# A change to a kernel

A Trainium2 kernel in Tile for eight cores. Each change is traced through the code before it is run; then its result is given, and at the end why.

## The inputs

From the reference program:

~~~python
kernel_name = 'mk_decoder_preln_d1_seqx_r4_ddf99a'
~~~

The reference program's inputs, by name, type and shape, before any split over the cores:

~~~text
x: bfloat16 [16, 256, 256]
ctx_1024: bfloat16 [16, 256, 256]
L0_attn_w_qkv: bfloat16 [256, 768]
L0_attn_w_out: bfloat16 [256, 256]
L0_xattn_igate_kernel: bfloat16 [768, 4]
L0_xattn_igate_bias: bfloat16 [4]
L0_xattn_fgate_kernel: bfloat16 [768, 4]
L0_xattn_fgate_bias: bfloat16 [4]
L0_xattn_outnorm_scale: bfloat16 [256]
L0_ffn_centroids: bfloat16 [16, 256]
L0_ffn_expert_biases: bfloat16 [16]
L0_ffn_Wr: bfloat16 [16, 256, 256]
L0_ffn_br: bfloat16 [16, 256]
L0_ffn_Ws: bfloat16 [2, 256, 256]
L0_ffn_bs: bfloat16 [2, 256]
~~~

## The kernel

This version passes the check below. Parts that the changes do not touch are left out, as marked.

~~~python
import ml_dtypes
import numpy as np
import concourse.bass as bass
import concourse.tile as tile
from concourse import mybir
F32 = mybir.dt.float32
BF16 = mybir.dt.bfloat16
ALU = mybir.AluOpType
ACT = mybir.ActivationFunctionType
AX = mybir.AxisListType
P = 128
BIG = 1.0e30
WARM_S = 0
def input_shard_spec():
    core = ("core_a", "core_b", "hbm")
    return {
        "x": (core, None, None),
        "ctx_1024": (core, None, None),
        "L0_ffn_Wr": (core, None, None),
    }
def _tables():
    inv = (1.0 / np.float32(10000.0) ** (np.arange(0, 16, 2, dtype=np.float32) / np.float32(16))).astype(np.float32)
    freqs = np.outer(np.arange(256, dtype=np.float32), inv).astype(np.float32)
    ct = np.repeat(np.cos(freqs), 2, axis=1)
    st = np.repeat(np.sin(freqs), 2, axis=1)
    st[:, 0::2] *= -1.0
    cs = np.tile(np.concatenate([ct.T, st.T], axis=0), (4, 1))
    i = np.arange(128)
# ... lines 29 to 42 left out
def kernel(tc, ins, outs):
# ... lines 44 to 51 left out
    V, S, G, T = nc.vector, nc.scalar, nc.gpsimd, nc.tensor
# ... lines 53 to 57 left out
    with tc.sbuf_pool(name="cst", bufs=1) as C, tc.sbuf_pool(name="wk", bufs=2) as WP, tc.psum_pool(name="ps", bufs=4) as PS:
        fixed = {}
        def view(ap, shape):
            n = int(np.prod(shape[1:]))
            ap = ap[0 : shape[0], 0:n]
            if len(shape) == 3:
                ap = ap.rearrange("p (a f) -> p a f", a=shape[1])
            if len(shape) == 4:
                ap = ap.rearrange("p (a b f) -> p a b f", a=shape[1], b=shape[2])
            return ap
        class W:
            @staticmethod
            def tile(shape, dt, name, tag, bufs=2):
                if fixed:
                    name, tag, bufs = name + "_f", tag + "_f", min(bufs, 2)
                return WP.tile(shape, dt, name=name, tag=tag, bufs=bufs)
        class FB:
            @staticmethod
            def tile(shape, dt, name, tag, bufs):
                return view(fixed[name], shape)
        def tr_tile(shape, dt=BF16):
            if fixed:
                return view(fixed["tr"], shape)
            return PS.tile(shape, dt, name="tr", tag="g", bufs=4)
        def mm_tile(shape, name="mm"):
            if fixed:
                return view(fixed[name], shape)
            return PS.tile(shape, F32, name=name, tag="g", bufs=4)
        with tc.block(schedule_with_timeline_sim=True):
            x_sb = C.tile([P, 4, 256], BF16, name="x_sb")
            xv = x.rearrange("b (t p) d -> p (b t) d", p=P)
            nc.sync.dma_start(out=x_sb[:, 0:2, :], in_=xv[:, 0:2, :])
            wq_sb = C.tile([P, 2, 768], BF16, name="wq_sb")
            nc.scalar.dma_start(out=wq_sb[:], in_=wqkv.rearrange("(c p) n -> p c n", p=P))
            ca = C.tile([P, 256], BF16, name="ca")
            nc.sync.dma_start(out=ca[:], in_=d_ca[:])
            S.preload_act_table_set("natural_log_exp_and_others")
            cst = C.tile([P, 256], F32, name="cst")
            nc.sync.dma_start(out=cst[:], in_=d_cs[:])
            nc.sync.dma_start(out=x_sb[:, 2:4, :], in_=xv[:, 2:4, :])
            wr_sb = C.tile([P, 2, 2, 256], BF16, name="wr_sb")
            nc.sync.dma_start(out=wr_sb[:], in_=Wr.rearrange("e (c p) d -> p e c d", p=P))
            ctx_sb = C.tile([P, 4, 256], BF16, name="ctx_sb")
            nc.sync.dma_start(out=ctx_sb[:], in_=ctx.rearrange("b (t p) d -> p (b t) d", p=P))
            cb = C.tile([P, 900], BF16, name="cb")
            nc.sync.dma_start(out=cb[:], in_=d_cb[:])
            wo_sb = C.tile([P, 2, 256], BF16, name="wo_sb")
            nc.sync.dma_start(out=wo_sb[:], in_=wout.rearrange("(c p) n -> p c n", p=P))
            nid4 = C.tile([4, 4], F32, name="nid4")
            nc.sync.dma_start(out=nid4[:], in_=d_nid[:])
            wg_sb = C.tile([P, 6, 2, 4], BF16, name="wg_sb")
            nc.sync.dma_start(out=wg_sb[:, :, 0, :], in_=wfg.rearrange("(c p) n -> p c n", p=P))
            nc.sync.dma_start(out=wg_sb[:, :, 1, :], in_=wig.rearrange("(c p) n -> p c n", p=P))
            gbrow = C.tile([1, 8], BF16, name="gbrow")
            nc.sync.dma_start(out=gbrow[:, 0:4], in_=bfg.rearrange("(o h) -> o h", o=1))
            nc.sync.dma_start(out=gbrow[:, 4:8], in_=big_.rearrange("(o h) -> o h", o=1))
            osc_row = C.tile([1, 256], BF16, name="osc_row")
            nc.sync.dma_start(out=osc_row[:], in_=osc.rearrange("(o d) -> o d", o=1))
            ws_sb = C.tile([P, 2, 2, 256], BF16, name="ws_sb")
            nc.sync.dma_start(out=ws_sb[:], in_=Ws.rearrange("e (c p) d -> p e c d", p=P))
            cen_sb = C.tile([16, 256], BF16, name="cen_sb")
            nc.sync.dma_start(out=cen_sb[:], in_=cen[:, :])
            eb_sb = C.tile([1, 16], BF16, name="eb_sb")
            nc.sync.dma_start(out=eb_sb[:], in_=eb.rearrange("(o e) -> o e", o=1))
            brs = C.tile([P, 256], BF16, name="brs")
# ... lines 123 to 130 left out
            eps = C.tile([P, 1], F32, name="eps")
            V.memset(eps[:], 1e-5)
            one_c = C.tile([P, 1], F32, name="one_c")
            V.memset(one_c[:], 1.0)
            ones_row = C.tile([1, 256], BF16, name="ones_row")
            G.memset(ones_row[:], 1.0)
            onesf = C.tile([4, 256], F32, name="onesf")
            G.memset(onesf[:], 1.0)
            vaug = C.tile([P, 2, 4, 2, 4, 17], BF16, name="vaug")
            G.memset(vaug[:].rearrange("p b g i h d -> p (b g i h) d")[:, :, 16:17], 1.0)
            vc = C.tile([P, 4, 4, 64], BF16, name="vc")
            ones_col = C.tile([P, 1], BF16, name="ones_col")
            V.memset(ones_col[:], 1.0)
            mrs = []
            for b in range(2):
                mr = C.tile([P, 256], BF16, name=f"mr{b}")
                G.memset(mr[:].bitcast(F32), 0.0)
                mrs.append(mr)
            gb2 = C.tile([1, 2, 8], BF16, name="gb2")
            junk = C.tile([P, 512], BF16, name="junk")
            V.memset(junk[:].bitcast(F32), 0.0)
            def warm(n, cols=512):
                pw = mm_tile([P, 512])
                for _ in range(n):
                    T.matmul(pw[:, 0:cols], lhsT=junk[:, 0:128], rhs=junk[:, 0:cols], start=True, stop=True)
            g4s = []
            for t in range(4):
                g4 = C.tile([P, 128], BF16, name=f"g4{t}")
# ... lines 159 to 162 left out
            for t in range(4):
                m = C.tile([P, 8], F32, name=f"m2f{t}")
                G.memset(m[:], 3.0e38)
                m2f.append(m)
            def rstd_of(src_tiles, n, tag):
                mv = W.tile([P, n, 2], F32, name=f"mv{tag}", tag=f"mv{tag}")
                sts = []
                for s in src_tiles:
                    st = W.tile([P, 6], F32, name="bnst", tag="bnst", bufs=4)
                    V.bn_stats(out=st[:], in_=s)
                    sts.append(st)
                for i, st in enumerate(sts):
                    V.bn_aggr(out=mv[:, i, :], in_=st[:])
                ln = W.tile([P, n], F32, name=f"ln{tag}", tag=f"ln{tag}")
                S.activation(out=ln[:], in_=mv[:, :, 1], func=ACT.Ln, bias=eps[:])
                rs = W.tile([P, n], F32, name=f"rs{tag}", tag=f"rs{tag}")
                S.activation(out=rs[:], in_=ln[:], func=ACT.Exp, scale=-0.5)
                return mv, rs
            wrt_my = C.tile([P, 2, 2, 256], BF16, name="wrt_my")
            wrt = C.tile([P, 8, 1024], BF16, name="wrt")
            def wprep(e):
                pt = tr_tile([P, 2, 256])
                for dc in range(2):
                    for oc in range(2):
                        T.transpose(pt[:, dc, oc * 128 : oc * 128 + 128], wr_sb[:, e, oc, dc * 128 : dc * 128 + 128], ident)
                V.tensor_copy(out=wrt_my[:, e, :, :], in_=pt[:])
                if e == 0:
                    return
                with tc.collective(replica_groups=[list(range(8))], shared_outs=[wrt[:]], sems=1) as cc:
                    (recv,) = cc.sems
                    inc = cc.remote_dma_broadcast_einops(
                        wrt[:], wrt_my[:].rearrange("p e c o -> p (e c o)"), remote_sem=recv, repeat="R p f -> S p R f"
                    )
                    cc.wait_inc(recv, inc, acquire=[wrt[:]])
            wpad = C.tile([P, 2, 32, 32], BF16, name="wpad")
            wqh = wq_sb[:, :, 0:512].rearrange("p c (h d) -> p c h d", d=16)
            def pad_weights(hs, copy):
                copy(out=wpad[:, :, hs, 0:16], in_=wqh[:, :, hs, :])
                for r in range(2):
                    copy(out=wpad[:, :, hs, 16 + r : 32 : 2], in_=wqh[:, :, hs, 1 - r : 16 : 2])
            xnT = C.tile([P, 2, 512], BF16, name="xnT")
            kT = C.tile([P, 2, 4, 256], BF16, name="kT")
            qT1 = C.tile([P, 2, 4, 256], BF16, name="qT1")
            x1 = C.tile([P, 4, 256], F32, name="x1")
            x2 = C.tile([P, 4, 256], F32, name="x2")
            oscb = C.tile([P, 256], BF16, name="oscb")
            ebb = C.tile([P, 16], BF16, name="ebb")
            ctxT = C.tile([P, 2, 512], BF16, name="ctxT")
            wsT = C.tile([P, 2, 256], BF16, name="wsT")
            cenT = C.tile([P, 2, 16], BF16, name="cenT")
            wg8 = C.tile([P, 4, 8], BF16, name="wg8")
            def front_stats(b):
                return rstd_of([x_sb[:, t, :] for t in (2 * b, 2 * b + 1)], 2, "a")
            def normed(src, b, mv_rs):
                mv, rs = mv_rs
                xns = []
                for i in range(2):
                    xn = W.tile([P, 256], BF16, name="xn", tag="xn", bufs=4)
                    V.tensor_scalar(out=xn[:], in0=src[:, 2 * b + i, :], scalar1=mv[:, i, 0:1], scalar2=rs[:, i : i + 1], op0=ALU.subtract, op1=ALU.mult)
                    xns.append(xn)
                return xns
            def front_tr(b, xns, copy):
                pt = tr_tile([P, 2, 256])
                for i in range(2):
                    for c in range(2):
                        T.transpose(pt[:, c, i * 128 : i * 128 + 128], xns[i][:, c * 128 : c * 128 + 128], ident)
                copy(out=xnT[:, :, b * 256 : b * 256 + 256], in_=pt[:])
            qcss = [C.tile([P, 4, 256], BF16, name=f"qcs{b}") for b in range(2)]
            def front_qk(b, g2, side):
                csb = cst[:].unsqueeze(1).to_broadcast([P, 2, 256])
                gs = slice(2 * g2, 2 * g2 + 2)
                hb, dst = ((0, qcss[b][:, gs, :]), (16, kT[:, b, gs, :]))[side]
                pp = mm_tile([P, 2, 256])
                for k in range(2):
                    h0 = hb + 8 * g2 + 4 * k
                    for c in range(2):
                        T.matmul(
                            pp[:, k, :],
                            lhsT=wpad[:, c, h0 : h0 + 4, :].rearrange("p h d -> p (h d)"),
                            rhs=xnT[:, c, b * 256 : b * 256 + 256],
                            start=c == 0,
                            stop=c == 1,
                        )
                V.tensor_tensor(out=dst, in0=pp[:], in1=csb, op=ALU.mult)
            def front_perm(b, g2, copy):
                pr = mm_tile([P, 2, 256])
                for k in range(2):
                    T.matmul(pr[:, k, :], lhsT=perm, rhs=qcss[b][:, 2 * g2 + k, :], start=True, stop=True)
                copy(out=qT1[:, b, 2 * g2 : 2 * g2 + 2, :], in_=pr[:])
            def front_v(b):
                pv = mm_tile([P, 2, 256])
                for i in range(2):
                    t = 2 * b + i
                    for c in range(2):
                        T.matmul(pv[:, i, :], lhsT=xnT[:, c, t * 128 : t * 128 + 128], rhs=wq_sb[:, c, 512:768], start=c == 0, stop=c == 1)
                for i in range(2):
                    S.copy(out=vaug[:, b, :, i, :, 0:16], in_=pv[:, i, :].rearrange("p (g h d) -> p g h d", g=4, h=4))
            def scores(PA, b, s_):
                g, jp = divmod(s_, 2)
                ps = PA.tile([P, 2, 512], F32, name="sc", tag="sc", bufs=2)
                for jj in range(WARM_S):
                    T.matmul(ps[:, jj, 384:512], lhsT=junk[:, 0:128], rhs=junk[:, 0:128], start=True, stop=True)
                for jj in range(2):
                    j = 2 * jp + jj
                    r = slice(32 * j, 32 * j + 32)
                    T.matmul(ps[:, jj, 0:256], lhsT=kT[r, b, g, 0:128], rhs=qT1[r, b, g, :], start=True, stop=True)
                    T.matmul(ps[:, jj, 256:384], lhsT=kT[r, b, g, 128:256], rhs=qT1[r, b, g, 128:256], start=True, stop=True)
                return ps
            def probs(ps):
                pT = W.tile([P, 2, 512], BF16, name="pT", tag="pT", bufs=4)
                S.activation(out=pT[:, :, 0:384], in_=ps[:, :, 0:384], func=ACT.Exp, scale=0.25)
                dg = pT[:].rearrange("p j (a m) -> p j a m", a=2)[:, :, :, 0:128]
                G.affine_select(out=dg, in_=dg, pattern=[[0, 2], [0, 2], [1, 128]], compare_op=ALU.is_ge, fill=0.0, base=0, channel_multiplier=-1)
                return pT
            ria = C.tile([P, 2, 2, 16], F32, name="ria")
            on = C.tile([P, 2, 2, 2, 2, 64], BF16, name="on")
# ... lines 279 to 301 left out
            def out_tr(b, i, copy):
                pt = tr_tile([P, 2, 128])
                for c in range(2):
                    T.transpose(pt[:, c, :], on[:, b, c, i].rearrange("p g f -> p (g f)"), ident)
                oTs[b, i] = W.tile([P, 2, 128], BF16, name="oT", tag="oT", bufs=4)
                copy(out=oTs[b, i][:], in_=pt[:])
            def out_proj(b, i):
                t = 2 * b + i
                pa = mm_tile([P, 256])
                for c in range(2):
                    T.matmul(pa[:], lhsT=oTs[b, i][:, c, :], rhs=wo_sb[:, c, :], start=c == 0, stop=c == 1)
                V.tensor_tensor(out=x1[:, t, :], in0=pa[:], in1=x_sb[:, t, :], op=ALU.add)
            def redo(b):
                kf = kT[:].rearrange("p b g t -> p (b g t)")
                qf = qT1[:].rearrange("p b g t -> p (b g t)")
                vf = vaug[:].rearrange("p b g i h d -> p (b g i h d)")
                onr = W.tile([P, 2, 2, 2, 64], BF16, name="onr", tag="onr", bufs=1)
                of = onr[:].rearrange("p c g i f -> p (c g i f)")
                with tc.For_i(0, 4, 1) as ig:
                    qc = W.tile([P, 256], BF16, name="qc", tag="qc", bufs=1)
                    V.tensor_copy(out=qc[:], in_=qf[:, bass.ds(ig * 256 + b * 1024, 256)])
                    kc = W.tile([P, 256], BF16, name="kc", tag="kc", bufs=1)
                    V.tensor_copy(out=kc[:], in_=kf[:, bass.ds(ig * 256 + b * 1024, 256)])
                    va = W.tile([P, 2, 4, 17], BF16, name="va", tag="va", bufs=1)
                    V.tensor_copy(out=va[:].rearrange("p i h d -> p (i h d)"), in_=vf[:, bass.ds(ig * 136 + b * 544, 136)])
                    bk = mm_tile([P, 512])
                    oacc = bk[:, 256:392].rearrange("p (i h d) -> p i h d", i=2, h=4)
                    for h in range(4):
                        r = slice(32 * h, 32 * h + 32)
                        sn = W.tile([P, 512], F32, name="sn", tag="sn", bufs=1)
                        T.matmul(bk[:, 0:128], lhsT=qc[r, 0:128], rhs=kc[r, 0:128], start=True, stop=True)
                        V.tensor_copy(out=sn[:, 0:128], in_=bk[:, 0:128])
                        T.matmul(bk[:, 0:256], lhsT=qc[r, 128:256], rhs=kc[r, :], start=True, stop=True)
                        V.tensor_copy(out=sn[:, 128:384], in_=bk[:, 0:256])
                        dg = sn[:].rearrange("p (a m) -> p a m", a=2)[:, :, 0:128]
                        G.affine_select(out=dg, in_=dg, pattern=[[0, 2], [-1, 128]], compare_op=ALU.is_ge, fill=-BIG, base=0, channel_multiplier=1)
                        nm = W.tile([P, 2], F32, name="nmr", tag="nmr", bufs=1)
                        V.tensor_reduce(out=nm[:, 0:1], in_=sn[:, 0:128], axis=AX.X, op=ALU.max, negate=True)
                        V.tensor_reduce(out=nm[:, 1:2], in_=sn[:, 128:384], axis=AX.X, op=ALU.max, negate=True)
                        V.tensor_scalar(out=nm[:], in0=nm[:], scalar1=0.25, scalar2=None, op0=ALU.mult)
                        pb = W.tile([P, 384], BF16, name="pb", tag="pb", bufs=1)
                        S.activation(out=pb[:, 0:128], in_=sn[:, 0:128], func=ACT.Exp, scale=0.25, bias=nm[:, 0:1])
                        S.activation(out=pb[:, 128:384], in_=sn[:, 128:384], func=ACT.Exp, scale=0.25, bias=nm[:, 1:2])
                        pt = tr_tile([P, 384])
                        for k in range(3):
                            T.transpose(pt[:, 128 * k : 128 * k + 128], pb[:, 128 * k : 128 * k + 128], ident)
                        pT = W.tile([P, 384], BF16, name="pTr", tag="pTr", bufs=1)
                        V.tensor_copy(out=pT[:], in_=pt[:])
                        v0, v1 = va[:, 0, h, :], va[:, 1, h, :]
                        T.matmul(oacc[:, 0, h, :], lhsT=pT[:, 0:128], rhs=v0, start=True, stop=True)
                        T.matmul(oacc[:, 1, h, :], lhsT=pT[:, 128:256], rhs=v0, start=True, stop=False)
                        T.matmul(oacc[:, 1, h, :], lhsT=pT[:, 256:384], rhs=v1, start=False, stop=True)
                    ov = oacc.rearrange("p i h d -> p (i h) d")
                    ri = W.tile([P, 8], F32, name="rir", tag="rir", bufs=1)
                    V.reciprocal(out=ri[:], in_=ov[:, :, 16])
                    V.tensor_tensor(
                        out=of[:, bass.ds(ig * 128, 128)].rearrange("p (h d) -> p h d", d=16),
                        in0=ov[:, :, 0:16],
                        in1=ri[:].unsqueeze(2).to_broadcast([P, 8, 16]),
                        op=ALU.mult,
                    )
                for c in range(2):
                    V.tensor_copy(out=on[:, b, c], in_=onr[:, c].rearrange("p g i f -> p i g f"))
                for i in range(2):
                    out_tr(b, i, V.tensor_copy)
                    out_proj(b, i)
                mlstm_tr(b, normed(x1, b, mlstm_stats(b)))
            def redo_if_unsafe(PB, fl, cms):
                flag = nc.values_load(fl[0:1, 0:1], skip_runtime_bounds_check_because="the flag is a comparison result, 0 or 1")
                fast = {k: gt[k, 1] for k in ("at", "et")}
                kept_gt, kept_cvs = dict(gt), dict(cvs)
                with tc.If(flag != 0, preferred_fallthrough_block=False):
                    hs = [PB.tile([P, 512], F32, name=f"fb{k}", tag="h", bufs=4) for k in range(3)]
                    mm = PS.tile([P, 512], F32, name="mm", tag="g", bufs=4)
                    tr = PS.tile([P, 512], BF16, name="tr", tag="g", bufs=4)
                    fixed.update(mm=mm, tr=tr, pf=hs[0], pk=hs[0], pd=hs[0], prow=hs[1], cv=hs[1], pcs=hs[2])
                    for b in range(2):
                        redo(b)
                        gates_ctx(FB, b)
                        gates_q(b)
                        gates_cs(b)
                        gates_e(b)
                        for h in range(4):
                            qk_raw(FB, b, h, V.tensor_copy)
                        for h in range(4):
                            cm = decay(FB, b, h)
                            if b == 0:
                                values(b, h, cm)
                            else:
                                V.tensor_copy(out=cms[b, h][:], in_=cm[:])
                        if b == 0:
                            mlstm_out(b)
                        else:
                            for k, dst in fast.items():
                                V.tensor_copy(out=dst[:], in_=gt[k, b][:])
                    fixed.clear()
                gt.update(kept_gt)
                cvs.update(kept_cvs)
            def unsafe_flag():
                mx = W.tile([P, 2], BF16, name="mx", tag="mx")
                rr = ria[:].rearrange("p b c h -> p (b c h)")
                V.tensor_reduce(out=mx[:, 0:1], in_=rr, axis=AX.X, op=ALU.max)
                V.tensor_reduce(out=mx[:, 1:2], in_=rr, axis=AX.X, op=ALU.min)
                pm = tr_tile([1, 2, 128])
                for k in range(2):
                    T.transpose(pm[:, k, :], mx[:, k : k + 1], ident)
                m2 = W.tile([1, 2], F32, name="m2", tag="m2")
                V.tensor_reduce(out=m2[:, 0:1], in_=pm[:, 0, :], axis=AX.X, op=ALU.max)
                V.tensor_reduce(out=m2[:, 1:2], in_=pm[:, 1, :], axis=AX.X, op=ALU.min)
                lo = W.tile([1, 1], F32, name="lo", tag="lo")
                V.tensor_scalar(out=lo[:], in0=m2[:, 1:2], scalar1=1e-25, scalar2=None, op0=ALU.is_lt)
                fl = W.tile([1, 1], mybir.dt.int32, name="fl", tag="fl")
                V.scalar_tensor_tensor(out=fl[:], in0=m2[:, 0:1], scalar=1e15, in1=lo[:], op0=ALU.is_gt, op1=ALU.max)
                return fl
            def prep_ctxT(b):
                pt = tr_tile([P, 2, 256])
                for i in range(2):
                    for c in range(2):
                        T.transpose(pt[:, c, i * 128 : i * 128 + 128], ctx_sb[:, 2 * b + i, c * 128 : c * 128 + 128], ident)
                V.tensor_copy(out=ctxT[:, :, b * 256 : b * 256 + 256], in_=pt[:])
            def prep_vc(b, copy):
                pv = mm_tile([P, 2, 256])
                for i in range(2):
                    for c in range(2):
                        tk = slice((2 * b + i) * 128, (2 * b + i) * 128 + 128)
                        T.matmul(pv[:, i, c * 128 : c * 128 + 128], lhsT=ctxT[:, c, tk], rhs=cenb, start=True, stop=True)
                copy(out=vc[:, 2 * b : 2 * b + 2, :, :], in_=pv[:].rearrange("p i (h d) -> p i h d", d=64))
            def prep_gw():
                wgv = wg_sb[:].rearrange("p c g h -> p c (g h)")
                G.tensor_scalar(out=wg8[:, 0:2], in0=wgv[:, 0:2], scalar1=8.0, scalar2=None, op0=ALU.mult)
                G.tensor_tensor(out=wg8[:, 2:4], in0=wgv[:, 2:4], in1=wgv[:, 4:6], op=ALU.add)
                G.tensor_copy(out=gb2[:], in_=gbrow[:].unsqueeze(1).to_broadcast([1, 2, 8]))
                G.tensor_tensor(out=wsm[:], in0=ws_sb[:, 0], in1=ws_sb[:, 1], op=ALU.add)
            wsm = C.tile([P, 2, 256], BF16, name="wsm")
            def prep_b():
                po = mm_tile([P, 272])
                T.matmul(po[:, 0:256], lhsT=ones_row[:, 0:128], rhs=osc_row[:], start=True, stop=True)
                T.matmul(po[:, 256:272], lhsT=ones_row[:, 0:128], rhs=eb_sb[:], start=True, stop=True)
                V.tensor_copy(out=oscb[:], in_=po[:, 0:256])
                V.tensor_copy(out=ebb[:], in_=po[:, 256:272])
                pt = tr_tile([P, 2, 256])
                for dc in range(2):
                    for oc in range(2):
                        T.transpose(pt[:, dc, oc * 128 : oc * 128 + 128], wsm[:, oc, dc * 128 : dc * 128 + 128], ident)
                V.tensor_scalar(out=wsT[:], in0=pt[:], scalar1=0.5, scalar2=None, op0=ALU.mult)
                pt = tr_tile([P, 2, 16])
                for c in range(2):
                    T.transpose(pt[:, c, :], cen_sb[:, c * 128 : c * 128 + 128], ident[0:16, 0:16])
                V.tensor_copy(out=cenT[:], in_=pt[:])
            qTs = [C.tile([P, 2, 256], BF16, name=f"mq{b}") for b in range(2)]
            def mlstm_stats(b):
                return rstd_of([x1[:, t, :] for t in (2 * b, 2 * b + 1)], 2, "b")
            def mlstm_tr(b, xns, dve=False):
                pt = tr_tile([P, 2, 256])
                for i in range(2):
                    for c in range(2):
                        T.transpose(pt[:, c, i * 128 : i * 128 + 128], xns[i][:, c * 128 : c * 128 + 128], ident)
                if dve:
                    V.tensor_scalar(out=qTs[b][:], in0=pt[:], scalar1=0.125, scalar2=None, op0=ALU.mult)
                else:
                    S.mul(out=qTs[b][:], in_=pt[:], mul=0.125)
            gt = {}
            def gates_ctx(PB, b):
                o = b * 256
                pf = PB.tile([P, 2, 8], F32, name="pf", tag="h", bufs=4)
                prow = PB.tile([4, 256], F32, name="prow", tag="h", bufs=4)
                T.matmul(pf[:].rearrange("p i k -> p (i k)"), lhsT=ones_row[:, 0:128], rhs=gb2[:].rearrange("p i k -> p (i k)"), start=True, stop=False, skip_group_check=True)
                for i in range(2):
                    for c in range(2):
                        T.matmul(pf[:, i, :], lhsT=ctxT[:, c, o + i * 128 : o + i * 128 + 128], rhs=wg8[:, 2 + c, :], start=False, stop=False, skip_group_check=True)
                T.matmul(prow[:], lhsT=gbrow[:, 4:8], rhs=ones_row[:], start=True, stop=False, skip_group_check=True)
                for c in range(2):
                    T.matmul(prow[:], lhsT=wg8[:, 2 + c, 4:8], rhs=ctxT[:, c, o : o + 256], start=False, stop=False, skip_group_check=True)
                gt["pf", b], gt["prow", b] = pf, prow
            def gates_q(b):
                pf, prow = gt["pf", b], gt["prow", b]
                qT = qTs[b]
                for i in range(2):
                    for c in range(2):
                        T.matmul(pf[:, i, :], lhsT=qT[:, c, i * 128 : i * 128 + 128], rhs=wg8[:, c, :], start=False, stop=c == 1, skip_group_check=True)
                for c in range(2):
                    T.matmul(prow[:], lhsT=wg8[:, c, 4:8], rhs=qT[:, c, :], start=False, stop=False, skip_group_check=True)
                lf = W.tile([P, 2, 4], F32, name="lf", tag="lf")
                ex = W.tile([P, 2, 4], F32, name="ex", tag="ex")
                fp = pf[:, :, 0:4]
                S.activation(out=ex[:], in_=fp, func=ACT.Abs)
                S.activation(out=ex[:], in_=ex[:], func=ACT.Exp, scale=-1.0)
                S.activation(out=ex[:], in_=ex[:], func=ACT.Ln, bias=one_c[:])
                V.scalar_tensor_tensor(out=lf[:], in0=fp, scalar=0.0, in1=ex[:], op0=ALU.min, op1=ALU.subtract)
                lfh = W.tile([P, 2, 4], BF16, name="lfh", tag="lfh")
                lfl = W.tile([P, 2, 4], BF16, name="lfl", tag="lfl")
                V.tensor_copy(out=lfh[:], in_=lf[:])
                V.tensor_tensor(out=lfl[:], in0=lf[:], in1=lfh[:], op=ALU.subtract)
                ai = W.tile([P, 2, 4], F32, name="ai", tag="ai")
                V.tensor_copy(out=ai[:], in_=pf[:, :, 4:8])
                gt["lf", b], gt["ai", b] = (lfh, lfl), ai
            def gates_cs(b):
                prow, lfs = gt["prow", b], gt["lf", b]
                mr = mrs[b]
                for tl in lfs:
                    T.matmul(prow[:], lhsT=tl[:, 0, :], rhs=ntri2, start=False, stop=False, skip_group_check=True)
                    T.matmul(prow[:, 128:256], lhsT=tl[:, 1, :], rhs=ntri, start=False, stop=tl is lfs[1], skip_group_check=True)
                M = W.tile([4, 256], F32, name="M", tag="M")
                V.tensor_tensor_scan(out=M[:], data0=onesf[:], data1=prow[:], initial=-3.0e38, op0=ALU.mult, op1=ALU.max)
                V.tensor_scalar(out=mr[0:4], in0=M[:], scalar1=-1.0, scalar2=None, op0=ALU.mult)
                V.scalar_tensor_tensor(out=mr[32:36], in0=M[:], scalar=-1.0, in1=mr[0:4], op0=ALU.mult, op1=ALU.subtract)
                pcs = mm_tile([P, 3, 2, 4], "pcs")
                def cs_mm(dst, i, last):
                    todo = [(ntri, 0)] if i == 0 else [(nones, 0), (ntri, 1)]
                    todo = [(w, tl[:, ii, :]) for tl in lfs for w, ii in todo]
                    for k, (w, rhs) in enumerate(todo):
                        T.matmul(dst, lhsT=w, rhs=rhs, start=k == 0, stop=last and k == len(todo) - 1, skip_group_check=True)
                for i in range(2):
                    cs_mm(pcs[:, 0, i, :], i, True)
                at = W.tile([P, 2, 4], F32, name="at", tag="at")
                V.tensor_tensor(out=at[:], in0=gt["ai", b][:], in1=pcs[:, 0], op=ALU.add)
                gt["pcs", b], gt["at", b], gt["M", b] = pcs, at, M
                gt["cs_mm", b] = cs_mm
            def gates_e(b):
                pcs, M = gt["pcs", b], gt["M", b]
                for i in range(2):
                    gt["cs_mm", b](pcs[:, 1, i, :], i, False)
                    T.matmul(pcs[:, 1, i, :], lhsT=M[:, i * 128 : i * 128 + 128], rhs=nid4[:], start=False, stop=True, skip_group_check=True)
                et = W.tile([P, 2, 4], F32, name="et", tag="et")
                S.activation(out=et[:], in_=pcs[:, 1], func=ACT.Exp)
                gt["et", b] = et
            cvs = {}
            qks = C.tile([P, 8, 384], BF16, name="qks")
            def qk_raw(PB, b, h, copy):
                o = b * 256
                qT = qTs[b]
                r = slice(64 * (h % 2), 64 * (h % 2) + 64)
                hp = h // 2
                pk = PB.tile([P, 384], F32, name="pk", tag="h", bufs=4)
                T.matmul(pk[:, 0:256], lhsT=ctxT[r, hp, o : o + 128], rhs=qT[r, hp, :], start=True, stop=True)
                T.matmul(pk[:, 256:384], lhsT=ctxT[r, hp, o + 128 : o + 256], rhs=qT[r, hp, 128:256], start=True, stop=True)
                copy(out=qks[:, 4 * b + h, :], in_=pk[:])
            def decay(PB, b, h):
                hb = 4 * b + h
                at, mr = gt["at", b], mrs[b]
                pd = PB.tile([P, 384], F32, name="pd", tag="h", bufs=4)
                T.matmul(pd[:, 0:256], lhsT=hcol[:, h : h + 1].to_broadcast([P, 128]), rhs=mr[:], start=True, stop=True)
                T.matmul(pd[:, 256:384], lhsT=hcol[:, h : h + 1].to_broadcast([P, 128]), rhs=mr[:, 128:256], start=True, stop=True)
                D = W.tile([P, 512], BF16, name="D", tag="D", bufs=4)
                S.activation(out=D[:, 0:256], in_=pd[:, 0:256], func=ACT.Exp, bias=at[:, 0, h : h + 1])
                S.activation(out=D[:, 256:384], in_=pd[:, 256:384], func=ACT.Exp, bias=at[:, 1, h : h + 1])
                dg = D[:].rearrange("p (a m) -> p a m", a=2)[:, :, 0:128]
                G.affine_select(out=dg, in_=dg, pattern=[[0, 2], [1, 128]], compare_op=ALU.is_ge, fill=0.0, base=0, channel_multiplier=-1)
                cm = W.tile([P, 384], BF16, name="cm", tag="cm", bufs=4)
                V.tensor_tensor(out=cm[:], in0=qks[:, hb, :], in1=D[:, 0:384], op=ALU.mult)
                return cm
            def values(b, h, cm):
                t0, t1_ = 2 * b, 2 * b + 1
                if h == 0:
                    cvs[b] = mm_tile([P, 2, 4, 64], "cv")
                cv = cvs[b]
                dn = gt["pcs", b][:, 2]
                T.matmul(cv[:, 0, h, :], lhsT=cm[:, 0:128], rhs=vc[:, t0, h, :], start=True, stop=True)
                T.matmul(dn[:, 0, h : h + 1], lhsT=cm[:, 0:128], rhs=ones_col[:], start=True, stop=True)
                T.matmul(cv[:, 1, h, :], lhsT=cm[:, 128:256], rhs=vc[:, t0, h, :], start=True, stop=False)
                T.matmul(cv[:, 1, h, :], lhsT=cm[:, 256:384], rhs=vc[:, t1_, h, :], start=False, stop=True)
                T.matmul(dn[:, 1, h : h + 1], lhsT=cm[:, 128:256], rhs=ones_col[:], start=True, stop=False)
                T.matmul(dn[:, 1, h : h + 1], lhsT=cm[:, 256:384], rhs=ones_col[:], start=False, stop=True)
            def mlstm_out(b):
                Ts = (2 * b, 2 * b + 1)
                cv = cvs[b]
                et = gt["et", b]
                dn = gt["pcs", b][:, 2]
                sq = W.tile([P, 2, 4, 64], F32, name="sq", tag="sq")
                ss = W.tile([P, 2, 4], F32, name="ss", tag="ss")
                for i in range(2):
                    S.activation(out=sq[:, i], in_=cv[:, i], func=ACT.Square)
                den = W.tile([P, 2, 4], F32, name="den", tag="den")
                V.scalar_tensor_tensor(out=den[:], in0=dn, scalar=-1.0, in1=et[:], op0=ALU.mult, op1=ALU.max)
                V.tensor_tensor(out=den[:], in0=den[:], in1=dn, op=ALU.max)
                V.tensor_scalar(out=den[:], in0=den[:], scalar1=1e-6, scalar2=None, op0=ALU.add)
                r = W.tile([P, 2, 4], F32, name="r", tag="r")
                V.reciprocal(out=r[:], in_=den[:])
                for i in range(2):
                    V.tensor_reduce(out=ss[:, i], in_=sq[:, i], axis=AX.X, op=ALU.add)
                V.tensor_tensor(out=ss[:], in0=ss[:], in1=r[:], op=ALU.mult)
                V.tensor_tensor(out=ss[:], in0=ss[:], in1=r[:], op=ALU.mult)
                S.activation(out=ss[:], in_=ss[:], func=ACT.Ln, scale=1.0 / 64, bias=eps[:])
                S.activation(out=ss[:], in_=ss[:], func=ACT.Exp, scale=-0.5)
                V.tensor_tensor(out=r[:], in0=r[:], in1=ss[:], op=ALU.mult)
                nm = W.tile([P, 2, 4, 64], BF16, name="nm", tag="nm")
                for i, t in enumerate(Ts):
                    V.tensor_tensor(out=nm[:, i], in0=cv[:, i], in1=r[:, i].unsqueeze(2).to_broadcast([P, 4, 64]), op=ALU.mult)
                    nv = nm[:, i].rearrange("p h d -> p (h d)")
                    V.tensor_tensor(out=nv, in0=nv, in1=oscb[:], op=ALU.mult)
                    V.tensor_tensor(out=x2[:, t, :], in0=nv, in1=x1[:, t, :], op=ALU.add)
            osb = C.tile([P, 4, 256], BF16, name="osb")
            oall = C.tile([P, 4, 8, 256], BF16, name="oall")
            ms = {}
            def moe_u(t):
                mv, rs = rstd_of([x2[:, t, :]], 1, "c")
                ub = W.tile([P, 256], BF16, name="ub", tag="ub")
                V.tensor_scalar(out=ub[:], in0=x2[:, t, :], scalar1=mv[:, 0, 0:1], scalar2=rs[:], op0=ALU.subtract, op1=ALU.mult)
                s1 = W.tile([P, 2], F32, name="s1", tag="s1")
                G.tensor_scalar(out=s1[:, 0:1], in0=rs[:], scalar1=1.0, scalar2=None, op0=ALU.add)
                G.tensor_tensor(out=s1[:, 1:2], in0=rs[:], in1=mv[:, 0, 0:1], op=ALU.mult)
                xu = W.tile([P, 256], F32, name="xu", tag="xu", bufs=4)
                G.tensor_scalar(out=xu[:], in0=x2[:, t, :], scalar1=s1[:, 0:1], scalar2=s1[:, 1:2], op0=ALU.mult, op1=ALU.subtract)
                pt = tr_tile([P, 2, 128])
                for c in range(2):
                    T.transpose(pt[:, c, :], ub[:, c * 128 : c * 128 + 128], ident)
                uT = W.tile([P, 2, 128], BF16, name="uT", tag="uT", bufs=4)
                S.copy(out=uT[:], in_=pt[:])
                ms[t] = [uT, xu]
            def moe_route(t):
# ... lines 612 to 616 left out
                sc = W.tile([P, 16], F32, name="scr", tag="scr")
                V.tensor_tensor(out=sc[:], in0=pr[:], in1=ebb[:], op=ALU.add)
                m8 = W.tile([P, 8], F32, name="m8", tag="m8")
                V.max(out=m8[:], in_=sc[:])
                nmx = W.tile([P, 1], F32, name="nmx", tag="nmx")
                V.tensor_scalar(out=nmx[:], in0=m8[:, 0:1], scalar1=-1.0, scalar2=None, op0=ALU.mult)
                e = W.tile([P, 16], F32, name="e", tag="e")
                es = W.tile([P, 1], F32, name="es", tag="es")
                S.activation(out=e[:], in_=sc[:], func=ACT.Exp, bias=nmx[:], accum_out=es[:])
                V.tensor_copy(out=m2f[t][:, 0:2], in_=m8[:, 0:2])
                rep = W.tile([P, 16], F32, name="rep", tag="rep")
# ... lines 628 to 631 left out
            def moe_gT(t):
                pg = tr_tile([P, 128])
                T.transpose(pg[:], g4s[t][:], ident)
                gT = W.tile([P, 128], BF16, name="gT", tag="gT", bufs=4)
                V.tensor_copy(out=gT[:], in_=pg[:])
                ms[t] += [gT, None, {}]
            def moe_base(PM, t):
                uT, gT = ms[t][0], ms[t][2]
                po = ms[t][3] = PM.tile([P, 256], F32, name="po", tag="po", bufs=2)
                for c in range(2):
                    T.matmul(po[:], lhsT=uT[:, c, :], rhs=wsT[:, c, :], start=c == 0, stop=False)
                T.matmul(po[:], lhsT=gT[:], rhs=brs[:], start=False, stop=False)
            def moe_gu(PM, t, k):
                uT, gT = ms[t][0], ms[t][2]
                pb = PM.tile([P, 4, 128], F32, name="pb", tag="pb", bufs=2)
# ... lines 647 to 649 left out
                gbc = W.tile([P, 4, 128], BF16, name="gbc", tag="gbc", bufs=4)
                S.copy(out=gbc[:], in_=pb[:])
                gu = W.tile([P, 4, 2, 128], BF16, name="gu", tag="gu", bufs=8)
                V.tensor_tensor(
                    out=gu[:],
                    in0=uT[:].unsqueeze(1).to_broadcast([P, 4, 2, 128]),
                    in1=gbc[:].unsqueeze(2).to_broadcast([P, 4, 2, 128]),
                    op=ALU.mult,
                )
                ms[t][4][k] = gu
            def moe_mm(t, k):
                po, gu = ms[t][3], ms[t][4][k]
                for e4 in range(4):
                    e_ = 4 * k + e4
                    for c in range(2):
                        off = (e_ % 2) * 512 + c * 256
                        T.matmul(po[:], lhsT=gu[:, e4, c, :], rhs=wrt[:, e_ // 2, off : off + 256], start=False, stop=e_ == 15 and c == 1)
            def moe_out(t):
                xu, po = ms[t][1], ms[t][3]
                V.tensor_tensor(out=osb[:, t, :], in0=po[:], in1=xu[:], op=ALU.add)
            def gather(t):
                with tc.collective(replica_groups=[list(range(8))], shared_outs=[oall[:, t]], sems=1) as cc:
                    (recv,) = cc.sems
                    inc = cc.remote_dma_broadcast_einops(oall[:, t], osb[:, t, :], remote_sem=recv, repeat="R p f -> S p R f")
                    cc.wait_inc(recv, inc, acquire=[oall[:, t]])
                b, i = divmod(t, 2)
                ov = out.rearrange("(r b) (t p) d -> t b p r d", b=2, p=P)
                nc.sync.dma_start(out=ov[i, b], in_=oall[:, t])
            PE, DVE = mybir.EngineType.PE, mybir.EngineType.DVE
            VC = V.tensor_copy
            warm(10)
            st0 = front_stats(0)
            pad_weights(slice(0, 16), VC)
            xn0 = normed(x_sb, 0, st0)
            front_tr(0, xn0, S.copy)
            pad_weights(slice(16, 32), VC)
            warm(3)
            st1 = front_stats(1)
            front_qk(0, 0, 0)
            front_qk(0, 0, 1)
            front_qk(0, 1, 0)
            xn1 = normed(x_sb, 1, st1)
            front_perm(0, 0, S.copy)
            front_qk(0, 1, 1)
            front_v(0)
            front_tr(1, xn1, VC)
            front_perm(0, 1, S.copy)
            prep_gw()
            steps = [(b, s_) for b in range(2) for s_ in range(8)]
            st = {}
            with tc.psum_pool(name="psa", bufs=2) as PA:
                extra = {
                    0: [lambda: front_qk(1, 0, 0)],
                    1: [lambda: front_qk(1, 0, 1)],
                    2: [lambda: front_v(1)],
                    3: [lambda: front_qk(1, 1, 0)],
                    4: [lambda: front_qk(1, 1, 1)],
                    5: [lambda: front_perm(1, 0, VC)],
                    6: [lambda: front_perm(1, 1, VC)],
                    7: [lambda: prep_ctxT(0)],
                    8: [lambda: prep_ctxT(1)],
                    9: [lambda: out_tr(0, 0, VC), lambda: out_tr(0, 1, VC)],
                    10: [lambda: out_proj(0, 0), lambda: out_proj(0, 1), lambda: st.update(x0=normed(x1, 0, mlstm_stats(0)))],
                    11: [lambda: wprep(0)],
                    13: [lambda: wprep(1)],
                    14: [lambda: mlstm_tr(0, st["x0"], True)],
                }
                pend = [scores(PA, *steps[0]), scores(PA, *steps[1])]
                pTs = []
                for k, sb in enumerate(steps):
                    pTs.append(probs(pend[k]))
                    if k + 2 < 16:
                        pend.append(scores(PA, *steps[k + 2]))
                    if k > 0:
                        pv_step(*steps[k - 1], pTs[k - 1])
                    for f in extra.get(k, ()):
                        f()
                pv_step(*steps[15], pTs[15])
            with tc.psum_pool(name="psb", bufs=4) as PB:
                gates_ctx(PB, 0)
                gates_q(0)
                out_tr(1, 0, S.copy)
                out_tr(1, 1, S.copy)
                qk_raw(PB, 0, 0, S.copy)
                out_proj(1, 0)
                out_proj(1, 1)
                x1q = normed(x1, 1, mlstm_stats(1))
                gates_cs(0)
                qk_raw(PB, 0, 1, S.copy)
                fl = unsafe_flag()
                prep_vc(0, S.copy)
                gates_e(0)
                cms = {}
                cms[0, 0] = decay(PB, 0, 0)
                cms[0, 1] = decay(PB, 0, 1)
                qk_raw(PB, 0, 2, S.copy)
                qk_raw(PB, 0, 3, S.copy)
                mlstm_tr(1, x1q)
                gates_ctx(PB, 1)
                cms[0, 2] = decay(PB, 0, 2)
                values(0, 0, cms[0, 0])
                gates_q(1)
                cms[0, 3] = decay(PB, 0, 3)
                values(0, 1, cms[0, 1])
                qk_raw(PB, 1, 0, S.copy)
                values(0, 2, cms[0, 2])
                qk_raw(PB, 1, 1, S.copy)
                prep_b()
                values(0, 3, cms[0, 3])
                mlstm_out(0)
                gates_cs(1)
                qk_raw(PB, 1, 2, S.copy)
                qk_raw(PB, 1, 3, S.copy)
                prep_vc(1, S.copy)
                gates_e(1)
                cms[1, 0] = decay(PB, 1, 0)
                cms[1, 1] = decay(PB, 1, 1)
                cms[1, 2] = decay(PB, 1, 2)
                cms[1, 3] = decay(PB, 1, 3)
                redo_if_unsafe(PB, fl, cms)
            with tc.psum_pool(name="psm", bufs=2) as PM:
                moe_u(0)
                moe_u(1)
                moe_route(0)
                for h in range(4):
                    values(1, h, cms[1, h])
                moe_route(1)
                moe_gT(0)
                for k in range(4):
                    moe_gu(PM, 0, k)
                mlstm_out(1)
                moe_gT(1)
                moe_base(PM, 0)
                moe_mm(0, 0)
                moe_mm(0, 1)
                moe_u(2)
                moe_gu(PM, 1, 0)
                moe_gu(PM, 1, 1)
                moe_mm(0, 2)
                moe_route(2)
                moe_gu(PM, 1, 2)
                moe_gu(PM, 1, 3)
                moe_mm(0, 3)
                moe_gT(2)
                moe_u(3)
                moe_base(PM, 1)
                moe_out(0)
                gather(0)
                moe_mm(1, 0)
                moe_route(3)
                moe_mm(1, 1)
                moe_gT(3)
                for t in range(1, 4):
                    if t + 1 < 4:
                        moe_gu(PM, t + 1, 0)
                        moe_gu(PM, t + 1, 1)
                    moe_mm(t, 2)
                    if t + 1 < 4:
                        moe_gu(PM, t + 1, 2)
                        moe_gu(PM, t + 1, 3)
                        moe_base(PM, t + 1)
                    moe_mm(t, 3)
                    moe_out(t)
                    gather(t)
                    if t + 1 < 4:
                        moe_mm(t + 1, 0)
                        moe_mm(t + 1, 1)
~~~

## The check

Each version is built for the chip and then run in the instruction-level simulator with its race detector on. The run must end, and the outputs must be finite and agree with the reference within bounds. A version can fail by a data race, a semaphore race, a deadlock, NaN or inf, wrong values, a read of memory that it has not written, or a refusal by the build. The simulator fills memory that was never written with NaN and refuses most reads of bytes that still belong to an earlier tile. Tile gives a tile its slot at its first write; tiles of one tag take their slots in the order in which the code first writes them, while other ready work may be reordered; a deadlock over slots is found when the kernel is built.

## Change 1, to the kernel above

~~~diff
--- before.py
+++ after.py
@@ -366,37 +366,29 @@
                     out_tr(b, i, V.tensor_copy)
                     out_proj(b, i)
                 mlstm_tr(b, normed(x1, b, mlstm_stats(b)))
-            def redo_if_unsafe(PB, fl, cms):
+            def redo_if_unsafe(PB, fl, cms, nqk):
                 flag = nc.values_load(fl[0:1, 0:1], skip_runtime_bounds_check_because="the flag is a comparison result, 0 or 1")
-                fast = {k: gt[k, 1] for k in ("at", "et")}
-                kept_gt, kept_cvs = dict(gt), dict(cvs)
+                kept = dict(gt)
                 with tc.If(flag != 0, preferred_fallthrough_block=False):
-                    hs = [PB.tile([P, 512], F32, name=f"fb{k}", tag="h", bufs=4) for k in range(3)]
-                    mm = PS.tile([P, 512], F32, name="mm", tag="g", bufs=4)
+                    h0, h1 = [PB.tile([P, 512], F32, name=f"fb{k}", tag="h", bufs=4) for k in range(2)]
+                    mm, pcs = [PS.tile([P, 512], F32, name=k, tag="g", bufs=4) for k in ("mm", "pcs")]
                     tr = PS.tile([P, 512], BF16, name="tr", tag="g", bufs=4)
-                    fixed.update(mm=mm, tr=tr, pf=hs[0], pk=hs[0], pd=hs[0], prow=hs[1], cv=hs[1], pcs=hs[2])
-                    for b in range(2):
-                        redo(b)
-                        gates_ctx(FB, b)
-                        gates_q(b)
-                        gates_cs(b)
-                        gates_e(b)
-                        for h in range(4):
-                            qk_raw(FB, b, h, V.tensor_copy)
-                        for h in range(4):
-                            cm = decay(FB, b, h)
-                            if b == 0:
-                                values(b, h, cm)
-                            else:
-                                V.tensor_copy(out=cms[b, h][:], in_=cm[:])
-                        if b == 0:
-                            mlstm_out(b)
-                        else:
-                            for k, dst in fast.items():
-                                V.tensor_copy(out=dst[:], in_=gt[k, b][:])
+                    fixed.update(mm=mm, tr=tr, pf=h0, pk=h0, pd=h0, prow=h1, pcs=pcs)
+                    redo(0)
+                    gates_ctx(FB, 0)
+                    gates_q(0)
+                    gates_cs(0)
+                    gates_e(0)
+                    V.tensor_copy(out=kept["et", 0][:], in_=gt["et", 0][:])
+                    for h in range(4):
+                        qk_raw(FB, 0, h, V.tensor_copy)
+                        cm = decay(FB, 0, h)
+                        V.tensor_copy(out=cms[h][:], in_=cm[:])
+                    redo(1)
+                    for h in range(nqk):
+                        qk_raw(FB, 1, h, V.tensor_copy)
                     fixed.clear()
-                gt.update(kept_gt)
-                cvs.update(kept_cvs)
+                gt.update(kept)
             def unsafe_flag():
                 mx = W.tile([P, 2], BF16, name="mx", tag="mx")
                 rr = ria[:].rearrange("p b c h -> p (b c h)")
@@ -711,8 +703,8 @@
                     9: [lambda: out_tr(0, 0, VC), lambda: out_tr(0, 1, VC)],
                     10: [lambda: out_proj(0, 0), lambda: out_proj(0, 1), lambda: st.update(x0=normed(x1, 0, mlstm_stats(0)))],
                     11: [lambda: wprep(0)],
-                    13: [lambda: wprep(1)],
-                    14: [lambda: mlstm_tr(0, st["x0"], True)],
+                    14: [lambda: wprep(1)],
+                    12: [lambda: mlstm_tr(0, st["x0"], True)],
                 }
                 pend = [scores(PA, *steps[0]), scores(PA, *steps[1])]
                 pTs = []
@@ -728,36 +720,37 @@
             with tc.psum_pool(name="psb", bufs=4) as PB:
                 gates_ctx(PB, 0)
                 gates_q(0)
+                qk_raw(PB, 0, 0, S.copy)
                 out_tr(1, 0, S.copy)
                 out_tr(1, 1, S.copy)
-                qk_raw(PB, 0, 0, S.copy)
+                gates_cs(0)
                 out_proj(1, 0)
                 out_proj(1, 1)
                 x1q = normed(x1, 1, mlstm_stats(1))
-                gates_cs(0)
+                gates_e(0)
                 qk_raw(PB, 0, 1, S.copy)
                 fl = unsafe_flag()
                 prep_vc(0, S.copy)
-                gates_e(0)
                 cms = {}
                 cms[0, 0] = decay(PB, 0, 0)
                 cms[0, 1] = decay(PB, 0, 1)
                 qk_raw(PB, 0, 2, S.copy)
                 qk_raw(PB, 0, 3, S.copy)
                 mlstm_tr(1, x1q)
+                cms[0, 2] = decay(PB, 0, 2)
+                cms[0, 3] = decay(PB, 0, 3)
+                qk_raw(PB, 1, 0, S.copy)
+                redo_if_unsafe(PB, fl, [cms[0, h] for h in range(4)], 1)
+                values(0, 0, cms[0, 0])
                 gates_ctx(PB, 1)
-                cms[0, 2] = decay(PB, 0, 2)
-                values(0, 0, cms[0, 0])
                 gates_q(1)
-                cms[0, 3] = decay(PB, 0, 3)
                 values(0, 1, cms[0, 1])
-                qk_raw(PB, 1, 0, S.copy)
                 values(0, 2, cms[0, 2])
+                values(0, 3, cms[0, 3])
+                gates_cs(1)
+                prep_b()
+                mlstm_out(0)
                 qk_raw(PB, 1, 1, S.copy)
-                prep_b()
-                values(0, 3, cms[0, 3])
-                mlstm_out(0)
-                gates_cs(1)
                 qk_raw(PB, 1, 2, S.copy)
                 qk_raw(PB, 1, 3, S.copy)
                 prep_vc(1, S.copy)
@@ -766,7 +759,6 @@
                 cms[1, 1] = decay(PB, 1, 1)
                 cms[1, 2] = decay(PB, 1, 2)
                 cms[1, 3] = decay(PB, 1, 3)
-                redo_if_unsafe(PB, fl, cms)
             with tc.psum_pool(name="psm", bufs=2) as PM:
                 moe_u(0)
                 moe_u(1)
~~~

### Trace

1. Hunks in order.
 a. `redo_if_unsafe` gains `nqk`. PSUM tiles inside the If change from three "h" and two "g" to two "h" (`h0`, `h1`) and three "g" (`mm`, `pcs`, `tr`); the `cv` entry goes. `values` and `mlstm_out` leave the If. The body becomes: batch 0 in full up to `decay`, then `redo(1)` and `nqk` calls of `qk_raw`. `kept` replaces `fast`, `kept_gt`, `kept_cvs`.
 b. `wprep(1)` moves from step 13 to 14, `mlstm_tr(0, ...)` from 14 to 12.
 c. In `psb`: `qk_raw(PB, 0, 0)`, `gates_cs(0)`, `gates_e(0)`, `decay(0,2)`, `decay(0,3)`, `qk_raw(PB, 1, 0)` move up. The If comes before `values(0, ...)` and `gates_ctx(PB, 1)`. `prep_b` follows `gates_cs(1)`.
 d. The old call at the end of `psb` goes.

2. Names inside the If. `fixed` holds mm, tr, pf, pk, pd, prow, pcs. Does any callee ask for another? `redo` calls `mm_tile([P, 512])` ("mm") and `tr_tile`; `out_proj` asks for "mm"; `gates_ctx` takes pf and prow through `FB`; `gates_cs` asks for "pcs"; `qk_raw` pk; `decay` pd. The only user of "cv" is `values`, which no longer runs there. No lookup fails. `kept["et", 0]` exists because `gates_e(0)` stands before the If. `cms[h]` indexes the passed list of four tiles.

3. Sharing of fixed banks. `h0` serves pf, pk and pd. The last reads of pf are in `gates_q` (`ACT.Abs`, the `scalar_tensor_tensor`, the copy to `ai`); pk of head 0 is first written after that, and each pk is read by its copy before pd is written. Tile records these on the same tile, so each WAR is ordered. `h1` is only prow. `pcs` has a bank of its own, apart from `mm`, which `redo(1)` reuses later.

4. Accumulation bits. The Trainium skill's PSUM page says that a start matmul clears bits over the whole bank in the quadrants written. In `gates_ctx` the single start on pf covers all 16 columns, and later matmuls have `start=False`; prow is in another bank. In pcs each `cs_mm` group, with its M matmul, is finished before the next group starts. The redo does not interleave groups within a bank.

5. "g" slots at the If: four banks. Which outside tiles are live? `pcs` of batch 0 is held until `mlstm_out(0)`, now after the If. Tiles from `out_tr`, `out_proj`, `unsafe_flag`, `prep_vc(0)` and `mlstm_tr(1)` have their last readers before the If. `cvs[0]` is made in `values(0, 0, ...)`, after it. So 1 + 3 = 4, exactly full.
 Can a later tile take one first? `cv` is first written after the If's tiles in code order, and tiles of one tag keep that order; its matmul also reads `cms[0]`, written in the If. No cycle. The "psa" tiles belong to a closed pool. `pv_step` is left out, so its tiles are not judged.

6. "h" slots at the If: pf and prow of batch 0 end in `gates_q`/`gates_cs`, and every pk and pd is drained by its copy or exponentials. pf and prow of batch 1 come after, because `gates_ctx(PB, 1)` moved below. Two tiles out of four fit. Before, in (c), `qk_raw(PB, 0, 0)` precedes `gates_cs(0)`: pf, prow, pk make three. This also fits.

7. "g" after the If: pcs0, cv0, pcs1 are live, leaving one bank for `prep_b`: po, then pt, then pt. Each is drained by VectorE copies that depend on nothing later, so one bank suffices. `mlstm_out(0)` then reads `oscb`, written by `prep_b` just above it. `prep_vc(1)` needs only one bank too.

8. "cm" slots: `bufs=4`, and four batch 0 tiles are live at the If. `cms[1, 0]` comes after `values(0, 0..3)`, which free the slots. In the If, `cm_f` and `D_f` have two slots, and each is consumed by the next copy or product. `xn_f` and `bnst_f` need two at once and have two. `oT_f` is used one at a time.

9. Is the state after the If right? Fast consumers of batch 0: `values` reads `cms` (copied), `vc` (from the context, unaffected) and writes dn in the pcs tile; `mlstm_out(0)` reads `et` (copied into the kept tile), `x1` (rewritten by `out_proj`) and dn. `gt.update(kept)` puts back `gt["pcs", 0]`, so dn and its readers use the original bank, not the fixed one. `at` of batch 0 has no later reader.
 For batch 1: `redo(1)` rewrites `x1` and `qTs[1]`; `gates_ctx`, `gates_q` and `qk_raw(1, 1..3)` all follow. The one product already made is `qks[:, 4]`, and `range(nqk)` with nqk = 1 rewrites h = 0. The count matches the calls. `gt` has no batch 1 key inside the If.

10. Does anything read old redo inputs wrongly? `redo` reads kT, qT1, vaug, `x_sb`; all constants, last written in the attention phase. `mrs[0]` is rewritten in the If, after the four fast decays that read it. `mlstm_tr(1, x1q)` precedes the If, so the redo's write of `qTs[1]` is the later one. The copies into `et`, `cms` and `qks` are SBUF or PSUM-to-SBUF VectorE work, legal for that engine.

11. Moves in `extra`. `mlstm_tr(0)` at 12 needs `st["x0"]`, set at step 10. `qTs[0]` is then ready for `gates_q(0)` and `qk_raw(PB, 0, 0)`. `wprep(1)` at 14 still follows `wprep(0)` at 11, so `wrt_my[:, 0]` is written before the broadcast, and `acquire=[wrt[:]]` covers the `moe_mm` reads. The If contains no collective, so cores that branch differently wait on nothing of each other there.

12. `gates_cs(0)` and `gates_e(0)` moved up: both follow `gates_q(0)`, which sets lf and ai; `gates_e(0)` follows the M scan. The flag's input `ria` comes from `pv_step`, all issued before `psb`. `prep_vc(0)` reads `ctxT`, filled at steps 7 and 8.

13. Weighing. The riskiest new demand is the three "g" tiles beside the held pcs; it closes because `cvs[b] = mm_tile(...)` is now reached only after the If, giving four of four. The riskiest data point is stale batch 1 state, closed by `for h in range(nqk)` and by `gates_q(1)` and `qk_raw(1, 1..3)` coming after the If. No fault remains from the printed lines; the forecast is a pass, with the exactly full bank count as the remaining doubt.

Verdict before the run: it passes the check (chance of passing: 86 in 100).

### Result

The version passed the check.

## Why change 1 passed

A near version read memory that it had not written, or went out of bounds:

~~~text
concourse.bass_interp.WorkerFailure: Worker process crashed during simulation: 1 (exit code 1), 2 (exit code 1), 3 (exit code 1), 4 (exit code 1), 5 (exit code 1), 6 (exit code 1), 7 (exit code 1), 8 (exit code 1)
Worker 1 raised RuntimeError: Attempt to read data for sbuf tensor oscb_190 (id: 49) accessed memory that's uninitialized
(The other workers' errors are in this exception's `raised`, and on stderr.)
~~~

From that version to this one:

~~~diff
--- before.py
+++ after.py
@@ -749,7 +749,7 @@
                 values(0, 3, cms[0, 3])
                 gates_cs(1)
+                prep_b()
                 mlstm_out(0)
                 qk_raw(PB, 1, 1, S.copy)
-                prep_b()
                 qk_raw(PB, 1, 2, S.copy)
                 qk_raw(PB, 1, 3, S.copy)
~~~

The place that could most easily have broken is the order of `prep_b()` and `mlstm_out(0)`. `prep_b` is the only printed writer of `oscb`, through `V.tensor_copy(out=oscb[:], in_=po[:, 0:256])`. `mlstm_out(0)` reads it in `V.tensor_tensor(out=nv, in0=nv, in1=oscb[:], op=ALU.mult)`.

Tile takes dependencies from the order in which the code issues accesses. A read issued before the write has no producer to wait for. In the near version `prep_b()` stood after `mlstm_out(0)` and `qk_raw(PB, 1, 1, S.copy)`, and the simulator stopped with "sbuf tensor oscb_190 (id: 49) accessed memory that's uninitialized". In this version `prep_b()` stands between `gates_cs(1)` and `mlstm_out(0)`, so the multiply waits for the copy. The rule comes from the code and the message.

The If is the other risk. Its `mm`, `pcs` and `tr`, with batch 0's held `pcs`, make four "g" tiles for four slots, and `cvs[b] = mm_tile([P, 2, 4, 64], "cv")` is reached only after it. On the data side, `gt.update(kept)` restores the outer `pcs`, the copies into `kept["et", 0]` and `cms[h]` carry the redone values out, and `nqk` = 1 matches the one `qk_raw(PB, 1, 0, S.copy)` made earlier.

On a chip. No chip run of this version is shown, and a pass in the simulator leaves that open.

The trace in hindsight. The forecast was right. Step 7 decided it: `mlstm_out(0)` "reads `oscb`, written by `prep_b` just above it", though the weighing ranked the "g" slots and stale batch 1 state as the riskiest instead.
Step 10 is false in "all constants, last written in the attention phase": of the four, kT, qT1 and vaug are last written by `front_qk`, `front_perm` and `front_v` in that phase (batch 0's parts before it), and `x_sb` is loaded by DMA before it. Its conclusion stands, since no later printed line writes them.
The pass settles the build's slot doubt for "g". Whether the simulated run took the If's branch is not shown. Step 12 rested on the left-out `pv_step` for `ria`; step 5 left its tiles unjudged.

To carry over. When calls are reordered around a helper that fills a constant tile such as `oscb`, check that its write is issued before the first call that reads the tile, since a read issued earlier has no producer to wait for.
